# A change to a kernel

A Trainium2 kernel in raw Bass. Each change is traced through the code before it is run; then its result is given, and at the end why.

## The inputs

From the reference program:

~~~python
kernel_name = 'mk_prb_d1_jaxref_r8_89bb92'
~~~

The reference program's inputs, by name, type and shape:

~~~text
L0_attn_x: float32 [1, 2048, 128]
L0_attn_Wq: float32 [128, 128]
L0_attn_bq: float32 [128]
L0_attn_Wk: float32 [128, 128]
L0_attn_bk: float32 [128]
L0_attn_Wv: float32 [128, 128]
L0_attn_bv: float32 [128]
L0_attn_Wo: float32 [128, 128]
L0_attn_bo: float32 [128]
L0_ffn_gate_w: float32 [8, 128]
L0_ffn_lb_bias: float32 [8]
L0_ffn_expert_gate_w: float32 [8, 64, 128]
L0_ffn_expert_up_w: float32 [8, 64, 128]
L0_ffn_expert_down_w: float32 [8, 128, 64]
L0_ffn_shared_gate_w: float32 [128, 128]
L0_ffn_shared_up_w: float32 [128, 128]
L0_ffn_shared_down_w: float32 [128, 128]
~~~

## The kernel

This version passes the check below.

~~~python
from contextlib import ExitStack
import numpy as np
import concourse.bass as bass
from concourse import mybir
ALU = mybir.AluOpType
ACT = mybir.ActivationFunctionType
AX = mybir.AxisListType
F32 = mybir.dt.float32
BF16 = mybir.dt.bfloat16
P = 128
S = 2048
D = 128
H = 16
DK = D // H
PARTS = 3
THREE = PARTS * DK
ROWS = PARTS * THREE
K_DMAS, Q_DMAS = 1, PARTS
KT = S // P
QBLK = 512
QS = QBLK // P
NB = S // QBLK
PER_BLOCK = KT * QS
UNITS = NB * PER_BLOCK
BODY = 2 * QS
PAIRS = KT // 2
EBUF = 8
SCALE = float(1.0 / np.sqrt(DK).astype(np.float32))
LN_EPS = 1e-5
E = 8
I = 64
HT = (E * I + D) // P
TOP_EPS = 1e-8
TT = S // P
C_Q, C_K, C_V, C_O = 0, D, 2 * D, 3 * D
C_R = 4 * D
C_G = C_R + E
C_U = C_G + HT * P
C_ALL = C_U + HT * P
def layer_kernel(nc, x_in, w_in, down_in, cols_in, rows_in, out):
    with ExitStack() as ctx:
        def sb(name, shape, dt=F32):
            return ctx.enter_context(nc.sbuf_tensor(name, shape, dt))
        def ps(name, shape):
            return ctx.enter_context(nc.psum_tensor(name, shape, F32))
        def sem(name):
            return ctx.enter_context(nc.semaphore(name))
        ps_a = ps("scores_a", [P, 4, 512])
        ps_b = ps("scores_b", [P, 2, 512])
        ps_r = ps("reciprocals", [P, 512])
        ps_c = ps("context_bank", [P, 512])
        bank = [ps_a[:, i, :] for i in range(4)] + [ps_b[:, i, :] for i in range(2)] + [
            ps_r[:, :], ps_c[:, :]]
        k_parts_dram = nc.dram_tensor("k_parts", (KT, PARTS, D, P), BF16, kind="Internal").ap()
        q_parts_dram = nc.dram_tensor("q_parts", (KT, PARTS, D, P), BF16, kind="Internal").ap()
        x_sb = sb("x_sb", [P, TT, D])
        ex = sb("ex", [P, EBUF, 2048])
        kf, qf, rest = ex[:, 0, :], ex[:, 1, :], ex[:, 2:4, :]
        xn_flat, xnT = ex[:, 4, :], ex[:, 5, :]
        xn = xn_flat.rearrange("p (t d) -> p t d", d=D)
        rt = ex[:, 6, 0:11 * TT * E].rearrange("p (i t e) -> p i t e", i=11, e=E)
        sel_pat = ex[0:E, 7, 0:E * I].rearrange("p (e i) -> p e i", i=I)
        w_sb = sb("w_sb", [D, C_ALL])
        down_sb = sb("down_sb", [P, HT, D])
        cols_sb = sb("cols_sb", [P, 2])
        rows_sb = sb("rows_sb", [P, 2 * D + E])
        ident = sb("ident", [P, P])
        neg_ident = sb("neg_ident", [P, P], BF16)
        zeros = sb("zeros", [P, P], BF16)
        ones_col = sb("ones_col", [P, 1])
        rank = sb("rank", [P, E])
        stats = sb("stats", [P, TT, 6])
        mv = sb("mv", [P, TT, 2])
        ln_t = sb("ln_t", [P, 6, TT])
        q_parts = sb("q_parts_sb", [P, PARTS, S], BF16)
        k_parts = sb("k_parts_sb", [P, PARTS, S], BF16)
        rs = sb("rs", [P, 6, TT])
        sel = sb("sel", [P, TT, E], BF16)
        route_sums = sb("route_sums", [P, 2 * E])
        wm = sb("wm", [E, 4])
        sel_pat_bf = sb("sel_pat_bf", [E, E * I], BF16)
        selT = sb("selT", [E, S], BF16)
        weight_of = sb("weight_of", [P, HT - 1])
        silu = xn_flat[:, 0:1024].rearrange("p (b n) -> p b n", b=2)
        gu = xn_flat[:, 1024:2048].rearrange("p (b n) -> p b n", b=2)
        hid = sb("hid", [P, 2, HT, 512])
        v_pad = sb("v_pad", [P, KT, 4, 4, 32])
        v_st = sb("v_st", [P, 2, H, 32])
        k_st = sb("k_st", [ROWS, 2, H, P], BF16)
        q_st = sb("q_st", [ROWS, QS, H, P], BF16)
        copies = sb("copies", [P, 5, 512], BF16)
        mx_t = sb("mx_t", [P, 3, 512], BF16)
        mx_h = sb("mx_h", [P, 256], BF16)
        mx = sb("mx", [P, P], BF16)
        ln_z = sb("ln_z", [P, 2, P])
        r0 = sb("r0", [P, 2, P])
        z_copy = sb("z_copy", [P, 2, P])
        sum2 = hid[:, 0, 0:4, :].rearrange("p (b g) n -> p b g n", b=2)
        sum4 = hid[:, 1, 0:2, :]
        ctxT = hid[:, 1, 2, :]
        o_sb = hid[:, 1, 3, :].rearrange("p (t d) -> p t d", d=D)
        s_x = [sem(f"x_loaded{c}") for c in range(4)]
        s_wa = sem("attention_weights_loaded")
        s_wm = sem("mlp_weights_loaded")
        s_rows = sem("rows_loaded")
        s_const = sem("constants_ready")
        s_cst = sem("constants_begun")
        s_vz = sem("v_pad_zeroed")
        s_xbo = sem("x_plus_bo")
        s_dve = sem("dve_step")
        s_std = sem("std_ready")
        s_xn = sem("xn_ready")
        s_xT = sem("xn_transposed")
        s_xnT = sem("xnT_copied")
        s_qk = sem("qk_projected")
        s_qkf = sem("qk_biased")
        s_p0 = sem("part0_ready")
        s_r0 = sem("rest0_ready")
        s_p1 = sem("part1_ready")
        s_p2 = sem("part2_ready")
        s_wk = [sem(f"k_parts_written{c}") for c in range(4)]
        s_wq = [sem(f"q_parts_written{c}") for c in range(4)]
        s_vp = sem("v_projected")
        s_vs = sem("v_scattered")
        s_lg = sem("logits_ready")
        s_lb = sem("biased_logits_ready")
        s_le = sem("logits_exp_ready")
        s_var = sem("variances_ready")
        s_sel = sem("selection_ready")
        s_selT = sem("selection_transposed")
        s_selc = sem("selection_copied")
        s_rs = sem("route_sums_ready")
        s_ws = sem("route_sums_over_tokens")
        s_mw = sem("mean_weights_ready")
        s_wh = sem("weights_per_hidden_row")
        s_gate = sem("gate_ready")
        s_um = sem("up_and_mask_ready")
        s_silu = sem("silu_ready")
        s_g2 = sem("gated_up_ready")
        s_h = sem("hidden_ready")
        s_dn = sem("down_ready")
        s_base = sem("base_ready")
        s_k = [sem(f"keys_staged{i}") for i in range(2)]
        s_v = [sem(f"values_staged{i}") for i in range(2)]
        s_q = [sem(f"queries_staged{i}") for i in range(QS)]
        s_sc = [sem(f"scores_ready{g}") for g in range(4)]
        s_cp = [sem(f"scores_copied{g}") for g in range(4)]
        s_tree = sem("max_tree_step")
        s_m = sem("max_ready")
        s_sub = [sem(f"scores_shifted{g}") for g in range(4)]
        s_e = [sem(f"exp_ready{g}") for g in range(4)]
        s_pair = sem("pair_sums_ready")
        s_quad = sem("quad_sums_ready")
        s_z = sem("z_ready")
        s_ln = sem("ln_z_ready")
        s_zc = sem("z_copied")
        s_rr = sem("rough_reciprocal_ready")
        s_nw = sem("newton_product_ready")
        s_r = sem("reciprocal_ready")
        s_p = sem("probs_ready")
        s_pv = sem("context_added")
        s_ctx = sem("context_copied")
        s_proj = sem("output_projected")
        s_fin = sem("output_ready")
        s_out = sem("output_written")
        CONSTS = 6 + E
        TREE = 4
        def wait(eng, s, value):
            if not isinstance(value, int) or value > 0:
                eng.wait_ge(s, value)
        def bank_of(g, par):
            return 2 * g + par if g < 2 else 2 + g
        def z_bank(par):
            return ps_a[:, 1 - par, :]
        def copy_at(g, par):
            return 2 * g + par if g < 2 else 4
        def qk_bank(c, n):
            return 2 + (2 * c + n) % 6
        def v_bank(c):
            return 4 + c % 4
        def exists(u, low=0):
            return not isinstance(u, int) or low <= u < UNITS
        def blocks(eng, step, block_start=None):
            def body(qb, pair, first):
                u0 = qb * PER_BLOCK + pair * BODY
                for j in range(BODY):
                    step(u0, j, qb, pair, first)
            body(0, 0, True)
            with eng.Fori(1, PAIRS) as pair:
                body(0, pair, False)
            with eng.Fori(1, NB - 1) as qb:
                body(qb, 0, True)
                with eng.Fori(1, PAIRS) as pair:
                    body(qb, pair, False)
            body(NB - 1, 0, True)
            with eng.Fori(1, PAIRS - 1) as pair:
                body(NB - 1, pair, False)
            body(NB - 1, PAIRS - 1, False)
        block = ctx.enter_context(nc.Block())
        @block.sync
        def _(sp):
            for c in range(4):
                sp.dma_start(x_sb[:, 4 * c:4 * c + 4, :],
                             x_in[512 * c:512 * c + 512, :].rearrange("(t p) d -> p t d", p=P)
                             ).then_inc(s_x[c], 16)
            sp.dma_start(down_sb[:, :, :], down_in).then_inc(s_wm, 16)
            for c in range(4):
                for parts, dram, s, n in ((k_parts, k_parts_dram, s_wk, 2 * c + 1),
                                          (q_parts, q_parts_dram, s_wq, 2 * c + 2)):
                    sp.wait_ge(s_p2, n)
                    for i in range(PARTS):
                        sp.dma_start(
                            dram[4 * c:4 * c + 4, i].rearrange("t r n -> r t n"),
                            parts[:, i, 512 * c:512 * c + 512].rearrange("r (t n) -> r t n", n=P)
                        ).then_inc(s[c], 16)
            def parts_of(dram, tile):
                return dram[bass.ds(tile, 1)].rearrange("a i (d h) n -> (a i d) (h n)", d=DK)
            def stage_k(kt, i2):
                sp.dma_start(k_st[:, i2].rearrange("r h n -> r (h n)"),
                             parts_of(k_parts_dram, kt).unsqueeze(0).broadcast_to(
                                 [PARTS, THREE, H * P])).then_inc(s_k[i2], 16)
            def stage_q(qb, s):
                src = parts_of(q_parts_dram, qb * QS + s)
                for i in range(PARTS):
                    sp.dma_start(q_st[THREE * i:THREE * i + THREE, s].rearrange("r h n -> r (h n)"),
                                 src[DK * i:DK * i + DK].unsqueeze(0).broadcast_to([PARTS, DK, H * P])
                                 ).then_inc(s_q[s], 16)
            def stage_v(kt, i2):
                sp.dma_start(v_st[:, i2].rearrange("p h c -> p (h c)"),
                             v_pad[:, bass.ds(kt, 1)].rearrange("p a j i c -> p (a j i c)")
                             ).then_inc(s_v[i2], 16)
            def two_tiles(qb, pair, first):
                for i2 in range(2):
                    kt = 2 * pair + i2
                    u = qb * PER_BLOCK + pair * BODY + i2 * QS
                    wait(sp, s_sc[3], u - QS)
                    stage_k(kt, i2)
                    if first and i2 == 0:
                        for s in range(QS):
                            wait(sp, s_sc[3], u - QS + s + 1)
                            stage_q(qb, s)
                    wait(sp, s_pv, u - QS)
                    stage_v(kt, i2)
            def store(qb):
                sp.wait_ge(s_fin, qb + 1)
                dst = out[bass.ds(qb * QBLK, QBLK), :].rearrange("(t p) d -> p t d", p=P)
                sp.dma_start(dst, o_sb[:, :, :]).then_inc(s_out, 16)
            for c in range(4):
                sp.wait_ge(s_wk[c], 16 * PARTS)
                sp.wait_ge(s_wq[c], 16 * PARTS)
            sp.wait_ge(s_vs, 16)
            two_tiles(0, 0, True)
            with sp.Fori(1, PAIRS) as pair:
                two_tiles(0, pair, False)
            with sp.Fori(1, NB) as qb:
                two_tiles(qb, 0, True)
                store(qb - 1)
                with sp.Fori(1, PAIRS) as pair:
                    two_tiles(qb, pair, False)
            store(NB - 1)
            sp.wait_ge(s_out, 16 * NB)
        @block.gpsimd
        def _(pool):
            pool.memset(ident[:, :], 0.0).then_inc(s_cst, 1)
            pool.memset(neg_ident[:, :], 0.0).then_inc(s_cst, 1)
            pool.memset(sel_pat[:, :, :], 0.0).then_inc(s_cst, 1)
            pool.memset(sel_pat_bf[:, :], 0.0).then_inc(s_cst, 1)
            pool.wait_ge(s_cst, 4)
            pool.affine_select(out=ident[:, :], in_=ident[:, :], compare_op=ALU.not_equal, fill=1.0,
                               base=0, pattern=[[-1, P]], channel_multiplier=1).then_inc(s_const, 1)
            pool.affine_select(out=neg_ident[:, :], in_=neg_ident[:, :], compare_op=ALU.not_equal,
                               fill=-1.0, base=0, pattern=[[-1, P]], channel_multiplier=1
                               ).then_inc(s_const, 1)
            pool.affine_select(out=sel_pat[:, :, :], in_=sel_pat[:, :, :], compare_op=ALU.not_equal,
                               fill=1.0, base=0, pattern=[[-1, E], [0, I]], channel_multiplier=1
                               ).then_inc(s_const, 1)
            pool.affine_select(out=sel_pat_bf[:, :].rearrange("e (b c) -> e b c", c=I),
                               in_=sel_pat_bf[:, :].rearrange("e (b c) -> e b c", c=I),
                               compare_op=ALU.not_equal, fill=1.0, base=0, pattern=[[-1, E], [0, I]],
                               channel_multiplier=1).then_inc(s_const, 1)
            pool.memset(zeros[:, :], 0.0).then_inc(s_const, 1)
            pool.memset(ones_col[:, :], 1.0).then_inc(s_const, 1)
            for e in range(E):
                pool.memset(rank[:, e:e + 1], float(E - e)).then_inc(s_const, 1)
            pool.memset(v_pad[:, :, :, :, :], 0.0).then_inc(s_vz, 1)
            for c in range(4):
                for n, (f, parts) in enumerate(((kf, k_parts), (qf, q_parts))):
                    sl = slice(512 * c, 512 * c + 512)
                    pool.wait_ge(s_p0, 2 * c + n + 1)
                    pool.tensor_tensor(rest[:, n, sl], f[:, sl], parts[:, 0, sl], ALU.subtract
                                       ).then_inc(s_r0, 1)
            for c in range(4):
                for n, parts in enumerate((k_parts, q_parts)):
                    sl = slice(512 * c, 512 * c + 512)
                    pool.wait_ge(s_r0, 2 * c + n + 1)
                    pool.wait_ge(s_p1, 2 * c + n + 1)
                    pool.tensor_tensor(parts[:, 2, sl], rest[:, n, sl], parts[:, 1, sl], ALU.subtract
                                       ).then_inc(s_p2, 1)
            pool.wait_ge(s_xn, 4)
            pool.wait_ge(s_rows, 16)
            pool.tensor_tensor(x_sb[:, :, :], x_sb[:, :, :],
                               rows_sb[:, D:2 * D].unsqueeze(1).broadcast_to([P, TT, D]), ALU.add
                               ).then_inc(s_xbo, 1)
            def step(u0, j, qb, pair, first):
                u = u0 + j
                e = ex[:, j % EBUF, :]
                pool.wait_ge(s_e[2], u + 1)
                pool.wait_ge(s_e[3], u + 1)
                wait(pool, s_quad, u - 1)
                pool.tensor_tensor(sum2[:, j % 2, 0, :], e[:, 1024:1536], e[:, 1536:2048], ALU.add
                                   ).then_inc(s_pair, 1)
                pool.wait_ge(s_e[0], u + 1)
                pool.wait_ge(s_e[1], u + 1)
                pool.tensor_tensor(sum2[:, j % 2, 1, :], e[:, 0:512], e[:, 512:1024], ALU.add
                                   ).then_inc(s_pair, 1)
                pool.wait_ge(s_pair, 2 * u + 2)
                wait(pool, s_z, u - 1)
                pool.tensor_tensor(sum4[:, j % 2, :], sum2[:, j % 2, 0, :], sum2[:, j % 2, 1, :], ALU.add
                                   ).then_inc(s_quad, 1)
            pool.wait_ge(s_dn, 4)
            blocks(pool, step)
        @block.scalar
        def _(act):
            act.dma_start(w_sb[:, 0:C_G], w_in[:, 0:C_G]).then_inc(s_wa, 16)
            act.dma_start(cols_sb[:, :], cols_in).then_inc(s_wa, 16)
            act.dma_start(rows_sb[:, :], rows_in.partition_broadcast(P)).then_inc(s_rows, 16)
            act.dma_start(w_sb[:, C_G:C_ALL], w_in[:, C_G:C_ALL]).then_inc(s_wm, 16)
            act.wait_ge(s_var, 1)
            act.activation(ln_t[:, 1, :], ln_t[:, 0, :], ACT.Sqrt).then_inc(s_std, 1)
            for c in range(4):
                act.wait_ge(s_xT, c + 1)
                act.copy(xnT[:, 512 * c:512 * c + 512], bank[c]).then_inc(s_xnT, 1)
            act.wait_ge(s_lb, 1)
            act.activation(rt[:, 1], rt[:, 0], ACT.Exp, scale=-1.0).then_inc(s_le, 1)
            act.wait_ge(s_wa, 32)
            for c in range(4):
                for n, (f, parts, col) in enumerate(((kf, k_parts, 1), (qf, q_parts, 0))):
                    sl = slice(512 * c, 512 * c + 512)
                    act.wait_ge(s_qk, 2 * c + n + 1)
                    act.activation(f[:, sl], bank[qk_bank(c, n)], ACT.Identity, bias=cols_sb[:, col:col + 1]
                                   ).then_inc(s_qkf, 1)
                    act.wait_ge(s_qkf, 2 * c + n + 1)
                    act.copy(parts[:, 0, sl], f[:, sl]).then_inc(s_p0, 1)
            for c in range(4):
                act.wait_ge(s_selT, c + 1)
                act.activation(selT[:, 512 * c:512 * c + 512], bank[c][0:E], ACT.Identity, scale=-1.0
                               ).then_inc(s_selc, 1)
            for n in range(4 * HT):
                act.wait_ge(s_gate, n + 1)
                if n >= 2:
                    act.wait_ge(s_h, n - 1)
                act.activation(silu[:, n % 2, :], bank[n % 2], ACT.Silu).then_inc(s_silu, 1)
                if n < 8:
                    c, parts = n // 2, (k_parts, q_parts)[n % 2]
                    sl = slice(512 * c, 512 * c + 512)
                    act.wait_ge(s_r0, n + 1)
                    act.copy(parts[:, 1, sl], rest[:, n % 2, sl]).then_inc(s_p1, 1)
            def exp_of(g, u, j):
                act.wait_ge(s_sub[g], u + 1)
                act.activation(ex[:, j % EBUF, 512 * g:512 * g + 512], bank[bank_of(g, j % 2)],
                               ACT.Exp, scale=SCALE).then_inc(s_e[g], 1)
            def copy_of(g, u, par):
                act.wait_ge(s_sc[g], u + 1)
                act.copy(copies[:, copy_at(g, par), :], bank[bank_of(g, par)]).then_inc(s_cp[g], 1)
            def rough_reciprocal(u, par):
                act.wait_ge(s_z, u + 1)
                wait(act, s_r, u - 1)
                z = z_bank(par)[:, 0:P]
                act.activation(ln_z[:, par, :], z, ACT.Ln).then_inc(s_ln, 1)
                act.copy(z_copy[:, par, :], z).then_inc(s_zc, 1)
                act.wait_ge(s_ln, u + 1)
                act.activation(r0[:, par, :], ln_z[:, par, :], ACT.Exp, scale=-1.0).then_inc(s_rr, 1)
            act.preload_act_table_set("natural_log_exp_and_others")
            for g in (0, 1, 2):
                copy_of(g, 0, 0)
            copy_of(1, 1, 1)
            def context_out(uc, qb):
                act.wait_ge(s_pv, uc + 1)
                act.copy(ctxT[:, :], ps_c[:, :]).then_inc(s_ctx, 1)
            def step(u0, j, qb, pair, first):
                u = u0 + j
                wait(act, s_pv, u - EBUF + 1)
                for g in (2, 3):
                    exp_of(g, u, j)
                if exists(u + 1):
                    for g in (2, 0):
                        copy_of(g, u + 1, (j + 1) % 2)
                for g in (0, 1):
                    exp_of(g, u, j)
                if exists(u + 2):
                    copy_of(1, u + 2, j % 2)
                if exists(u - 1):
                    rough_reciprocal(u - 1, (j - 1) % 2)
                if first and j == 3 and not (isinstance(qb, int) and qb == 0):
                    context_out(u - 4, qb - 1)
            blocks(act, step)
            rough_reciprocal(UNITS - 1, 1)
            context_out(UNITS - 1, NB - 1)
        @block.vector
        def _(dve):
            steps = [0]
            def link(ins):
                steps[0] += 1
                ins.then_inc(s_dve, 1)
                dve.wait_ge(s_dve, steps[0])
            def note(ins):
                steps[0] += 1
                ins.then_inc(s_dve, 1)
            for t in range(TT):
                if t % 4 == 0:
                    dve.wait_ge(s_x[t // 4], 16)
                note(dve.bn_stats(stats[:, t, :], x_sb[:, t, :]))
            dve.wait_ge(s_dve, steps[0])
            for t in range(TT):
                note(dve.bn_aggr(mv[:, t, :], stats[:, t, :]))
            dve.wait_ge(s_dve, steps[0])
            dve.tensor_scalar(ln_t[:, 0, :], mv[:, :, 1], LN_EPS, None, ALU.add).then_inc(s_var, 1)
            dve.wait_ge(s_std, 1)
            link(dve.reciprocal(ln_t[:, 2, :], ln_t[:, 1, :]))
            link(dve.tensor_tensor(ln_t[:, 3, :], ln_t[:, 0, :], ln_t[:, 2, :], ALU.mult))
            link(dve.tensor_tensor(ln_t[:, 4, :], ln_t[:, 3, :], ln_t[:, 1, :], ALU.add))
            link(dve.reciprocal(ln_t[:, 5, :], ln_t[:, 4, :]))
            link(dve.tensor_scalar(ln_t[:, 2, :], ln_t[:, 5, :], 2.0, None, ALU.mult))
            for t in range(TT):
                ins = dve.tensor_scalar(xn[:, t, :], x_sb[:, t, :], mv[:, t, 0:1], ln_t[:, 2, t:t + 1],
                                        ALU.subtract, ALU.mult)
                if t % 4 == 3:
                    ins.then_inc(s_xn, 1)
            dve.wait_ge(s_lg, 1)
            dve.wait_ge(s_rows, 16)
            dve.wait_ge(s_const, CONSTS)
            logits = bank[0][:, 0:TT * E].rearrange("p (t e) -> p t e", e=E)
            dve.tensor_tensor(rt[:, 0], logits,
                              rows_sb[:, 2 * D:2 * D + E].unsqueeze(1).broadcast_to([P, TT, E]),
                              ALU.add).then_inc(s_lb, 1)
            dve.wait_ge(s_le, 1)
            link(dve.tensor_scalar(rt[:, 2], rt[:, 1], 1.0, None, ALU.add))
            link(dve.reciprocal(rt[:, 3], rt[:, 2]))
            rank_b = rank[:, :].unsqueeze(1).broadcast_to([P, TT, E])
            def over_experts(v):
                return v.unsqueeze(2).broadcast_to([P, TT, E])
            def top(scores, best, hot, t0, k0):
                link(dve.tensor_reduce(best, scores, AX.X, ALU.max))
                link(dve.tensor_tensor(rt[:, t0], scores, over_experts(best), ALU.is_ge))
                link(dve.tensor_tensor(rt[:, t0 + 1], rt[:, t0], rank_b, ALU.mult))
                link(dve.tensor_reduce(rs[:, k0], rt[:, t0 + 1], AX.X, ALU.max))
                link(dve.tensor_tensor(hot, rt[:, t0 + 1], over_experts(rs[:, k0]), ALU.is_equal))
            top(rt[:, 3], rs[:, 0], rt[:, 6], 4, 2)
            link(dve.scalar_tensor_tensor(rt[:, 7], rt[:, 6], -4.0, rt[:, 3], ALU.mult, ALU.add))
            top(rt[:, 7], rs[:, 1], rt[:, 10], 8, 3)
            dve.tensor_tensor(sel[:, :, :], rt[:, 6], rt[:, 10], ALU.add).then_inc(s_sel, 1)
            dve.wait_ge(s_vz, 1)
            for c in range(4):
                dve.wait_ge(s_vp, c + 1)
                src = bank[v_bank(c)].rearrange("p (t j i d) -> p t j i d", t=4, j=4, i=4)
                bias = rows_sb[:, 0:D].rearrange("p (j i d) -> p j i d", j=4, i=4)
                for i in range(4):
                    dve.tensor_tensor(v_pad[:, 4 * c:4 * c + 4, :, i, DK * i:DK * i + DK],
                                      src[:, :, :, i, :],
                                      bias[:, :, i, :].unsqueeze(1).broadcast_to([P, 4, 4, DK]),
                                      ALU.add).then_inc(s_vs, 1)
            link(dve.scalar_tensor_tensor(rs[:, 4], rs[:, 0], TOP_EPS, rs[:, 1], ALU.add, ALU.add))
            link(dve.reciprocal(rs[:, 5], rs[:, 4]))
            link(dve.tensor_tensor(rs[:, 2], rs[:, 0], rs[:, 5], ALU.mult))
            link(dve.tensor_tensor(rs[:, 3], rs[:, 1], rs[:, 5], ALU.mult))
            link(dve.tensor_tensor(rt[:, 4], rt[:, 6], over_experts(rs[:, 2]), ALU.mult))
            link(dve.tensor_tensor(rt[:, 5], rt[:, 10], over_experts(rs[:, 3]), ALU.mult))
            link(dve.tensor_tensor(rt[:, 8], rt[:, 4], rt[:, 5], ALU.add))
            dve.wait_ge(s_sel, 1)
            dve.tensor_reduce(route_sums[:, 0:E], rt[:, 8].rearrange("p t e -> p e t"),
                              AX.X, ALU.add).then_inc(s_rs, 1)
            dve.tensor_reduce(route_sums[:, E:2 * E], sel[:, :, :].rearrange("p t e -> p e t"),
                              AX.X, ALU.add).then_inc(s_rs, 1)
            dve.wait_ge(s_ws, 1)
            link(dve.tensor_scalar(wm[:, 0:1], bank[7][0:E, 1:2], 1.0, None, ALU.max))
            link(dve.reciprocal(wm[:, 1:2], wm[:, 0:1]))
            dve.tensor_tensor(wm[:, 2:3], bank[7][0:E, 0:1], wm[:, 1:2], ALU.mult).then_inc(s_mw, 1)
            dve.wait_ge(s_wh, 1)
            link(dve.tensor_copy(weight_of[:, :], bank[7][:, 8:8 + HT - 1]))
            for c in range(4):
                if c >= 2:
                    dve.wait_ge(s_dn, c - 1)
                for p in range(HT):
                    n = HT * c + p
                    dve.wait_ge(s_silu, n + 1)
                    dve.wait_ge(s_um, n + 1)
                    routed = p < HT - 1
                    dst = gu[:, n % 2, :] if routed else hid[:, c % 2, p, :]
                    ins = dve.tensor_tensor(dst, silu[:, n % 2, :], bank[2 + n % 2], ALU.mult)
                    ins.then_inc(s_g2 if routed else s_h, 1)
                    if routed:
                        dve.wait_ge(s_g2, (HT - 1) * c + p + 1)
                        dve.scalar_tensor_tensor(hid[:, c % 2, p, :], gu[:, n % 2, :],
                                                 weight_of[:, p:p + 1], bank[4 + n % 2],
                                                 ALU.mult, ALU.mult).then_inc(s_h, 1)
                if c == 1:
                    dve.wait_ge(s_xbo, 1)
                if c >= 1:
                    dve.wait_ge(s_dn, c)
                    dve.tensor_tensor(
                        x_sb[:, 4 * (c - 1):4 * c, :].rearrange("p t d -> p (t d)"),
                        x_sb[:, 4 * (c - 1):4 * c, :].rearrange("p t d -> p (t d)"),
                        bank[6 + (c - 1) % 2], ALU.add).then_inc(s_base, 1)
            def tree(u, k, dst, a, b):
                if k > 1:
                    dve.wait_ge(s_tree, TREE * u + k - 1)
                dve.tensor_tensor(dst, a, b, ALU.max).then_inc(s_tree, 1)
            def max_0_7(u, par):
                dve.wait_ge(s_cp[0], u + 1)
                dve.wait_ge(s_cp[1], u + 1)
                tree(u, 1, mx_t[:, 0, :], copies[:, copy_at(0, par), :], copies[:, copy_at(1, par), :])
            def max_8_11(u):
                dve.wait_ge(s_cp[2], u + 1)
                tree(u, 2, mx_t[:, 1, :], mx_t[:, 0, :], copies[:, copy_at(2, 0), :])
            def max_12_15(u):
                dve.wait_ge(s_sc[3], u + 1)
                tree(u, 3, mx_t[:, 2, :], mx_t[:, 1, :], bank[bank_of(3, 0)])
            def max_half(u):
                tree(u, 4, mx_h[:, :], mx_t[:, 2, 0:256], mx_t[:, 2, 256:512])
            def max_one(u):
                dve.wait_ge(s_tree, TREE * (u + 1))
                dve.tensor_tensor(mx[:, :], mx_h[:, 0:128], mx_h[:, 128:256], ALU.max
                                  ).then_inc(s_m, 1)
            def newton_product(u, par):
                dve.wait_ge(s_rr, u + 1)
                dve.wait_ge(s_zc, u + 1)
                wait(dve, s_r, u)
                dve.scalar_tensor_tensor(ps_r[:, 2 * P:3 * P], z_copy[:, par, :], -1.0, r0[:, par, :],
                                         ALU.mult, ALU.mult).then_inc(s_nw, 1)
            def reciprocal(u, par):
                dve.wait_ge(s_nw, u + 1)
                wait(dve, s_p, u - 1)
                dve.scalar_tensor_tensor(ps_r[:, P * par:P * par + P], ps_r[:, 2 * P:3 * P], 2.0, r0[:, par, :],
                                         ALU.add, ALU.mult).then_inc(s_r, 1)
            def probabilities(u, j):
                r = ps_r[:, P * (j % 2):P * (j % 2) + P].unsqueeze(1).broadcast_to([P, H, P])
                wait(dve, s_r, u + 1)
                e = ex[:, j % EBUF, :].rearrange("p (h n) -> p h n", n=P)
                dve.tensor_tensor(e, e, r, ALU.mult).then_inc(s_p, 1)
            def finish(qb, par):
                dve.wait_ge(s_proj, qb + 1)
                wait(dve, s_out, 16 * qb)
                rows = x_sb[:, bass.ds(qb * QS, QS), :].rearrange("p t d -> p (t d)")
                dve.tensor_tensor(o_sb[:, :, :].rearrange("p t d -> p (t d)"), rows, z_bank(par),
                                  ALU.add).then_inc(s_fin, 1)
            max_0_7(0, 0)
            max_8_11(0)
            max_12_15(0)
            max_half(0)
            max_one(0)
            dve.wait_ge(s_dn, 4)
            dve.tensor_tensor(x_sb[:, 12:16, :].rearrange("p t d -> p (t d)"),
                              x_sb[:, 12:16, :].rearrange("p t d -> p (t d)"),
                              bank[7], ALU.add).then_inc(s_base, 1)
            def step(u0, j, qb, pair, first):
                u = u0 + j
                if exists(u - 3):
                    probabilities(u - 3, j - 3)
                if first and j == 4 and not (isinstance(qb, int) and qb == 0):
                    finish(qb - 1, 0)
                if exists(u + 1):
                    max_0_7(u + 1, (j + 1) % 2)
                    max_8_11(u + 1)
                if exists(u - 2):
                    newton_product(u - 2, j % 2)
                if exists(u + 1):
                    max_12_15(u + 1)
                if exists(u - 2):
                    reciprocal(u - 2, j % 2)
                if exists(u + 1):
                    max_half(u + 1)
                    max_one(u + 1)
            blocks(dve, step)
            for u in (UNITS - 3, UNITS - 2, UNITS - 1):
                if u > UNITS - 3:
                    newton_product(u, u % 2)
                    reciprocal(u, u % 2)
                probabilities(u, u)
            finish(NB - 1, 1)
        @block.tensor
        def _(pe):
            pe.wait_ge(s_const, 1)
            for c in range(4):
                pe.wait_ge(s_xn, c + 1)
                for t in range(4):
                    ins = pe.transpose(bank[c][:, P * t:P * t + P], xn[:, 4 * c + t, :], ident[:, :])
                ins.then_inc(s_xT, 1)
            pe.wait_ge(s_wm, 32)
            pe.wait_ge(s_xnT, 4)
            for t in range(TT):
                ins = pe.matmul(bank[0][:, E * t:E * t + E], xnT[:, P * t:P * t + P],
                                w_sb[:, C_R:C_R + E], start=True, stop=True)
            ins.then_inc(s_lg, 1)
            pe.wait_ge(s_wa, 32)
            for c in range(4):
                for n, col in enumerate((C_K, C_Q)):
                    if 2 * c + n >= 6:
                        pe.wait_ge(s_qkf, 2 * c + n - 5)
                    pe.matmul(bank[qk_bank(c, n)], w_sb[:, col:col + D], xnT[:, 512 * c:512 * c + 512],
                              start=True, stop=True).then_inc(s_qk, 1)
            for c in range(4):
                pe.wait_ge(s_qkf, 3 + c)
                for t in range(4):
                    ins = pe.matmul(bank[v_bank(c)][:, P * t:P * t + P],
                                    xnT[:, P * (4 * c + t):P * (4 * c + t) + P],
                                    w_sb[:, C_V:C_V + D], start=True, stop=True)
                ins.then_inc(s_vp, 1)
            pe.wait_ge(s_sel, 1)
            pe.wait_ge(s_qkf, 8)
            for c in range(4):
                for t in range(4):
                    ins = pe.matmul(bank[c][0:E, P * t:P * t + P], sel[:, 4 * c + t, :],
                                    neg_ident[:, :], start=True, stop=True)
                ins.then_inc(s_selT, 1)
            pe.wait_ge(s_rs, 2)
            pe.wait_ge(s_vs, 16)
            pe.wait_ge(s_const, CONSTS)
            for k in range(2):
                ins = pe.matmul(bank[7][0:E, k:k + 1], route_sums[:, E * k:E * k + E], ones_col[:, :],
                                start=True, stop=True)
            ins.then_inc(s_ws, 1)
            pe.wait_ge(s_selc, 4)
            pe.wait_ge(s_qkf, 8)
            def down(c):
                pe.wait_ge(s_h, HT * (c + 1))
                if c >= 2:
                    pe.wait_ge(s_base, c - 1)
                for t in range(4):
                    for p in range(HT):
                        ins = pe.matmul(bank[6 + c % 2][:, P * t:P * t + P],
                                        hid[:, c % 2, p, P * t:P * t + P], down_sb[:, p, :],
                                        start=(p == 0), stop=(p == HT - 1))
                ins.then_inc(s_dn, 1)
            for c in range(4):
                for p in range(HT):
                    n = HT * c + p
                    if n >= 2:
                        pe.wait_ge(s_silu, n - 1)
                    tok = xnT[:, 512 * c:512 * c + 512]
                    pe.matmul(bank[n % 2], w_sb[:, C_G + P * p:C_G + P * p + P], tok,
                              start=True, stop=True).then_inc(s_gate, 1)
                    if n >= 2:
                        pe.wait_ge(s_h, n - 1)
                    if p < HT - 1:
                        pe.matmul(bank[4 + n % 2], sel_pat_bf[:, P * p:P * p + P],
                                  selT[:, 512 * c:512 * c + 512], start=True, stop=True)
                    pe.matmul(bank[2 + n % 2], w_sb[:, C_U + P * p:C_U + P * p + P], tok,
                              start=True, stop=True).then_inc(s_um, 1)
                    if n == 0:
                        pe.wait_ge(s_mw, 1)
                        for i in range(HT - 1):
                            ins = pe.matmul(bank[7][:, 8 + i:9 + i],
                                            sel_pat[:, :, :].rearrange("e b c -> e (b c)")[:, P * i:P * i + P],
                                            wm[:, 2:3], start=True, stop=True)
                        ins.then_inc(s_wh, 1)
                if c >= 1:
                    down(c - 1)
            def scores(k, g):
                dst = bank[bank_of(g, k % 2)]
                for i in range(4):
                    ins = pe.matmul(dst[:, P * i:P * i + P], k_st[:, (k // QS) % 2, 4 * g + i, :],
                                    q_st[:, k % QS, 4 * g + i, :],
                                    start=(i == 0), stop=True, skip_group_check=True)
                ins.then_inc(s_sc[g], 1)
            def scores_a(u0, j, du, qb, pair, g=0):
                k = j + du
                u = u0 + k
                if k % QS == 0:
                    tiles = (u // BODY) + 1 if isinstance(u, int) else \
                        qb * PAIRS + pair + (1 if k >= BODY else 0) + 1
                    pe.wait_ge(s_k[(k // QS) % 2], 16 * K_DMAS * tiles)
                if isinstance(u, int):
                    if u % PER_BLOCK < QS:
                        pe.wait_ge(s_q[k % QS], 16 * Q_DMAS * (u // PER_BLOCK + 1))
                elif k >= BODY:
                    pe.wait_ge(s_q[k % QS], 16 * Q_DMAS * (qb + (pair + 1) // PAIRS + 1))
                elif isinstance(pair, int) and k < QS:
                    pe.wait_ge(s_q[k % QS], 16 * Q_DMAS * (qb + 1))
                scores(k, g)
            def shift(u, j):
                m = mx[:, :].unsqueeze(1).broadcast_to([P, 4, P])
                pe.wait_ge(s_m, u + 1)
                for g in (2, 0, 3, 1):
                    pe.matmul(bank[bank_of(g, j % 2)].rearrange("p (h n) -> p h n", n=P),
                              neg_ident[:, :], m, start=False, stop=True, skip_group_check=True
                              ).then_inc(s_sub[g], 1)
            def context(u, k, opens, qb, pair, part):
                if part == 0:
                    pe.wait_ge(s_p, u + 1)
                if part == 0 and k % QS == 0:
                    if isinstance(u, int):
                        pe.wait_ge(s_v[(k // QS) % 2], 16 * (u // BODY + 1))
                    else:
                        pe.wait_ge(s_v[(k // QS) % 2], 16 * (qb * PAIRS + pair + (-1 if k < 0 else 0) + 1))
                if opens and part == 0 and isinstance(u, int) and u == 0:
                    pe.wait_ge(s_base, 4)
                if opens and part == 0:
                    wait(pe, s_ctx, qb)
                    pe.matmul(ps_c[:, :], zeros[:, :], neg_ident[:, :].unsqueeze(1).broadcast_to(
                        [P, 4, P]), start=True, stop=True, skip_group_check=True)
                s = k % QS
                for i in (2 * part, 2 * part + 1):
                    for jj in range(4):
                        h = 4 * jj + i
                        ins = pe.matmul(ps_c[32 * jj:32 * jj + 32, P * s:P * s + P],
                                        v_st[:, (k // QS) % 2, h, :],
                                        ex[:, k % EBUF, P * h:P * h + P],
                                        start=False, stop=True, skip_group_check=True)
                if part:
                    ins.then_inc(s_pv, 1)
            def z_sum(u, k):
                pe.wait_ge(s_quad, u + 1)
                if exists(u + 1):
                    pe.wait_ge(s_e[0], u + 2)
                for h in range(4):
                    ins = pe.matmul(z_bank(k % 2)[:, 0:P], ident[:, :],
                                    sum4[:, k % 2, P * h:P * h + P], start=(h == 0), stop=(h == 3))
                ins.then_inc(s_z, 1)
            def project(qb, par):
                pe.wait_ge(s_ctx, qb + 1)
                for t in range(QS):
                    ins = pe.matmul(z_bank(par)[:, P * t:P * t + P], ctxT[:, P * t:P * t + P],
                                    w_sb[:, C_O:C_O + D], start=True, stop=True)
                ins.then_inc(s_proj, 1)
            pe.wait_ge(s_h, 4 * HT)
            scores_a(0, 0, 0, 0, 0)
            for g in (1, 2, 3):
                scores(0, g)
            scores_a(0, 0, 1, 0, 0, 1)
            down(3)
            def step(u0, j, qb, pair, first):
                u = u0 + j
                later = first and not (isinstance(qb, int) and qb == 0)
                shift(u, j)
                if exists(u + 1):
                    wait(pe, s_zc, u - 1)
                    wait(pe, s_ln, u - 1)
                    if later and j == 4:
                        pe.wait_ge(s_fin, qb)
                    scores(j + 1, 0)
                    for g in (2, 3):
                        pe.wait_ge(s_e[g], u + 1)
                        scores(j + 1, g)
                if exists(u - 4):
                    context(u - 4, j - 4, first and j == 4, qb, pair, 0)
                if exists(u - 1):
                    z_sum(u - 1, j - 1)
                if exists(u - 4):
                    context(u - 4, j - 4, first and j == 4, qb, pair, 1)
                if exists(u + 2):
                    pe.wait_ge(s_e[1], u + 1)
                    scores_a(u0, j, 2, qb, pair, 1)
                if later and j == 3:
                    pe.wait_ge(s_zc, u)
                    pe.wait_ge(s_ln, u)
                    project(qb - 1, 0)
            blocks(pe, step)
            z_sum(UNITS - 1, BODY - 1)
            for n in (4, 3, 2, 1):
                for part in range(2):
                    context(UNITS - n, BODY - n, False, NB - 1, PAIRS - 1, part)
            pe.wait_ge(s_zc, UNITS)
            pe.wait_ge(s_ln, UNITS)
            project(NB - 1, 1)
def kernel(**inputs):
    import concourse.bacc as bacc
    from concourse.bass_utils import run_bass_kernel_spmd
    a = {n.removeprefix("L0_"): np.asarray(v) for n, v in inputs.items()}
    def by_dim(w):
        return w.reshape(-1, H, DK).swapaxes(1, 2).reshape(-1, D)
    w = np.concatenate([
        by_dim(a["attn_Wq"].T), by_dim(a["attn_Wk"].T), a["attn_Wv"].T, a["attn_Wo"].T,
        a["ffn_gate_w"].T,
        a["ffn_expert_gate_w"].reshape(E * I, D).T, a["ffn_shared_gate_w"].T,
        a["ffn_expert_up_w"].reshape(E * I, D).T, a["ffn_shared_up_w"].T], axis=1)
    down = np.concatenate([a["ffn_expert_down_w"].swapaxes(1, 2).reshape(E * I, D),
                           a["ffn_shared_down_w"].T], axis=0)
    arrays = {
        "x": np.ascontiguousarray(a["attn_x"].reshape(S, D)),
        "w": np.ascontiguousarray(w),
        "down": np.ascontiguousarray(down.reshape(HT, P, D).swapaxes(0, 1)),
        "cols": np.ascontiguousarray(np.concatenate(
            [by_dim(a["attn_bq"]), by_dim(a["attn_bk"])], axis=0).T),
        "rows": np.concatenate([a["attn_bv"], a["attn_bo"], a["ffn_lb_bias"]]),
    }
    nc = bacc.Bacc("TRN2", target_bir_lowering=False, num_devices=1)
    args = [nc.dram_tensor(n, v.shape, mybir.dt.from_np(v.dtype), kind="ExternalInput").ap()
            for n, v in arrays.items()]
    out = nc.dram_tensor("out", (S, D), F32, kind="ExternalOutput").ap()
    layer_kernel(nc, *args, out)
    r = run_bass_kernel_spmd(nc, [arrays], core_ids=[0])
    return r.results[0]["out"].reshape(1, S, D)
~~~

## The check

Each version is built for the chip and then run in the instruction-level simulator with its race detector on. The run must end, and the outputs must be finite and agree with the reference within bounds. A version can fail by a data race, a semaphore race, a deadlock, NaN or inf, wrong values, a read of memory that it has not written, or a refusal by the build. The simulator fills memory that was never written with NaN and refuses most reads of bytes that still belong to an earlier tile.

## Change 1, to the kernel above

~~~diff
--- before.py
+++ after.py
@@ -233,11 +233,11 @@
                 for i2 in range(2):
                     kt = 2 * pair + i2
                     u = qb * PER_BLOCK + pair * BODY + i2 * QS
-                    wait(sp, s_sc[3], u - QS)
+                    wait(sp, s_sc[0], u - QS)
                     stage_k(kt, i2)
                     if first and i2 == 0:
                         for s in range(QS):
-                            wait(sp, s_sc[3], u - QS + s + 1)
+                            wait(sp, s_sc[0], u - QS + s + 1)
                             stage_q(qb, s)
                     wait(sp, s_pv, u - QS)
                     stage_v(kt, i2)
@@ -362,12 +362,13 @@
             def copy_of(g, u, par):
                 act.wait_ge(s_sc[g], u + 1)
                 act.copy(copies[:, copy_at(g, par), :], bank[bank_of(g, par)]).then_inc(s_cp[g], 1)
-            def rough_reciprocal(u, par):
+            def log_z(u, par):
                 act.wait_ge(s_z, u + 1)
                 wait(act, s_r, u - 1)
                 z = z_bank(par)[:, 0:P]
                 act.activation(ln_z[:, par, :], z, ACT.Ln).then_inc(s_ln, 1)
                 act.copy(z_copy[:, par, :], z).then_inc(s_zc, 1)
+            def rough_reciprocal(u, par):
                 act.wait_ge(s_ln, u + 1)
                 act.activation(r0[:, par, :], ln_z[:, par, :], ACT.Exp, scale=-1.0).then_inc(s_rr, 1)
             act.preload_act_table_set("natural_log_exp_and_others")
@@ -382,19 +383,24 @@
                 wait(act, s_pv, u - EBUF + 1)
                 for g in (2, 3):
                     exp_of(g, u, j)
+                if exists(u - 2):
+                    log_z(u - 2, j % 2)
                 if exists(u + 1):
-                    for g in (2, 0):
-                        copy_of(g, u + 1, (j + 1) % 2)
+                    copy_of(2, u + 1, (j + 1) % 2)
+                if exists(u - 2):
+                    rough_reciprocal(u - 2, j % 2)
+                if exists(u + 1):
+                    copy_of(0, u + 1, (j + 1) % 2)
                 for g in (0, 1):
                     exp_of(g, u, j)
                 if exists(u + 2):
                     copy_of(1, u + 2, j % 2)
-                if exists(u - 1):
-                    rough_reciprocal(u - 1, (j - 1) % 2)
                 if first and j == 3 and not (isinstance(qb, int) and qb == 0):
                     context_out(u - 4, qb - 1)
             blocks(act, step)
-            rough_reciprocal(UNITS - 1, 1)
+            for u in (UNITS - 2, UNITS - 1):
+                log_z(u, u % 2)
+                rough_reciprocal(u, u % 2)
             context_out(UNITS - 1, NB - 1)
         @block.vector
         def _(dve):
@@ -733,27 +739,24 @@
                 later = first and not (isinstance(qb, int) and qb == 0)
                 shift(u, j)
                 if exists(u + 1):
+                    for g in (2, 3):
+                        pe.wait_ge(s_e[g], u + 1)
+                        scores(j + 1, g)
                     wait(pe, s_zc, u - 1)
                     wait(pe, s_ln, u - 1)
                     if later and j == 4:
+                        pe.wait_ge(s_ctx, qb)
+                        project(qb - 1, 0)
                         pe.wait_ge(s_fin, qb)
                     scores(j + 1, 0)
-                    for g in (2, 3):
-                        pe.wait_ge(s_e[g], u + 1)
-                        scores(j + 1, g)
                 if exists(u - 4):
-                    context(u - 4, j - 4, first and j == 4, qb, pair, 0)
+                    for part in range(2):
+                        context(u - 4, j - 4, first and j == 4, qb, pair, part)
                 if exists(u - 1):
                     z_sum(u - 1, j - 1)
-                if exists(u - 4):
-                    context(u - 4, j - 4, first and j == 4, qb, pair, 1)
                 if exists(u + 2):
                     pe.wait_ge(s_e[1], u + 1)
                     scores_a(u0, j, 2, qb, pair, 1)
-                if later and j == 3:
-                    pe.wait_ge(s_zc, u)
-                    pe.wait_ge(s_ln, u)
-                    project(qb - 1, 0)
             blocks(pe, step)
             z_sum(UNITS - 1, BODY - 1)
             for n in (4, 3, 2, 1):
~~~

### Trace

1. The hunks, in order.
- SP `two_tiles`: the gates before `stage_k` and `stage_q` move from `s_sc[3]` to `s_sc[0]`, with the same values. Buffers: `k_st`, `q_st`.
- ACT: `rough_reciprocal` is split into `log_z` (reads the z bank, writes `ln_z` and `z_copy`) and the Exp into `r0`.
- ACT `step`: both halves now serve unit u-2 instead of u-1, placed around `copy_of(2, u+1)`. The tail runs units 254 and 255.
- PE `step`: scores g=2,3 move ahead of g=0. `project` moves from j==3 to j==4, ahead of `s_fin`. The two context parts become adjacent, ahead of `z_sum`.

2. SP gate: does `s_sc[0] >= n` still say that all reads of units below n are over? In a step PE now issues g=2, g=3, then `scores(j + 1, 0)`. Group 1 of unit u+1 was issued by `scores_a` one step earlier, so g=0 is the last group of a unit. By the Trainium skill's TensorE page, matmuls complete in program order. The exception is the prologue, where unit 0 runs 0,1,2,3. The first positive gate is pair 1, u=8: `s_sc[0] >= 4`. That is set in step 2 and so stands after all of units 0..3 (g=1 of unit 3 was in step 1). In the passing order g=3 was last, so the swap matches the reorder.

3. `stage_q` at qb=1: u=64, gates 61..64. `q_st[0]` was last read by unit 60, whose g=0 is count 61. PE first needs the new slot 0 in step 62 (`scores_a` for unit 64); count 61 arrives in step 59. Slot 3 needs count 64 from step 62 and is read in step 65. `stage_k(kt, 1)` gates on 64, also step 62, with `s_pv >= 60` ahead of it for `stage_v` (context(59), step 63). PE needs that key tile in step 66. No circle here.

4. Location of z: `z_bank(par)` is bank 1-par. z of unit u-2 and scores g=0 of unit u+1 share bank (u+1)%2. Can the later read by ACT be overwritten? Before `scores(j + 1, 0)` PE waits `s_zc` and `s_ln` at u-1, covering units 0..u-2. ACT performs `log_z(u-2)` in step u, so this edge is exactly sufficient. For u=2: z(0) is in bank 1, `scores(3,0)` goes to bank 1, and the wait is 1, met by log_z(0).

5. Early trips without a positive wait: in step 1, `scores(2,0)` overwrites bank 0, where exp g=0 of unit 0 reads. Step 0 ended with `pe.wait_ge(s_e[1], u + 1)`, and that exp follows exp g=0 on ACT. The Trainium skill calls the ScalarE queue strict FIFO. Moreover step 1 now waits `s_e[2] >= 2` first, later still on ACT. z(0) in step 1 goes to bank 1 after `s_e[0] >= 2`, the last reader of unit 1 there.

6. End: at u=255 `exists(u + 1)` is false, so PE skips the `s_zc` wait. z_sum(255) after the loop writes bank 0, where z(253) lies, and ACT reads z(253) only in step 255. Is that unordered? z_sum(255) itself waits only `s_quad >= 256`. However, z_sum(254), earlier on PE, waits `s_e[0] >= 256`: the exp g=0 of unit 255, issued on ACT after both reads of log_z(253). With ACT's FIFO the reads are over. z(254) sits in bank 1, apart, and is read in the tail. The last `project(NB - 1, 1)` writes bank 0 after `s_zc` and `s_ln` at 256.

7. ACT buffers: `log_z(u-2)` overwrites `ln_z`, `z_copy` of unit u-4. It waits `s_r >= u-3`, so reciprocal(u-4), and the newton product before it on DVE, are done. `r0` is overwritten after that same wait in program order. The Exp reads `ln_z` after `s_ln >= u-1`. Parity `j % 2` equals that of u-2 in every body, as bases are multiples of 8.

8. Deadlock in a middle step u. PE: shift(u) needs `s_m` u+1, from DVE step u-1. ACT: exp 2,3 then release PE's g=2,3. log_z(u-2) needs z_sum(u-2), in PE step u-1, and reciprocal(u-4), in DVE step u-2. copy_of(2,u+1) needs `scores(u+1,2)`, which PE issues before its `s_zc` wait; rough_reciprocal(u-2) follows. PE then issues g=0, copy_of(0) runs, then exp 0,1. DVE: probabilities(u-3) needs reciprocal(u-3), DVE step u-1; max_0_7(u+1) needs copy 0, which comes after the rough reciprocal on ACT; newton_product(u-2) therefore finds `s_rr` u-1 already coming. PE context(u-4) needs probabilities(u-4), DVE step u-1. z_sum(u-1) needs pool step u-1 and exp 0 of u. `scores_a` needs exp 1 of u, and copy_of(1,u+2) follows. Pool step u needs z_sum(u-2). All edges point backwards or to an already issued instruction.

9. `project` at j==4, u=u0+4: bank 1. Its former z, unit u0+2, is covered by `s_zc`, `s_ln >= u0+3`, the same numbers as the removed waits at j==3. Scores g=0 of u0+3 in bank 1 were consumed before z_sum(u0+2) could write. `s_ctx >= qb` comes from context_out at the end of ACT step u0+3, which needs `s_pv >= u0`: context(u0-1), PE step u0+3, now issued with both parts. copy_of(1,u0+5) ahead of it needs PE's last scores of step u0+3. No cycle.

10. DVE `finish` in step j==4 waits `s_proj` before max_0_7. Does project depend on DVE step 4? Its `s_zc` needs log_z(u0+2), hence `s_r >= u0+1`, DVE step u0+2; exp 2,3 need shift(u0+4), with `s_m` from DVE step u0+3. No. `finish` reads bank 1, then `s_fin` lets `scores(5,0)` write it; ACT meanwhile uses other banks. SP's store follows `s_pv >= u0` and `s_sc[0] >= u0`, both earlier.

11. PSUM bits: project, z_sum and scores each open the bank with start; between `scores(u+1,0)` and shift(u+1) only z_sum(u-1) is issued to a g=0 bank, the other parity's. The accumulation of the max onto the scores stays intact. `ps_c` is opened at j==4 after `s_ctx`, and the parts only sit closer together.

12. Tail: ACT step 255 covers unit 253, the tail 254 and 255. log_z(255) needs reciprocal(253), DVE step 255. DVE's tail does newton for 254 and 255 and probabilities for 253..255, matching `s_rr` counts 255 and 256. PE's last contexts need `s_p` 253..256. Each unit is served once; `s_zc` and `s_ln` reach 256. In-place probabilities still follow pool's reads through `s_r`, `s_rr`, `s_z`, `s_quad`.

13. No fault survives. The riskiest access is z_sum(255) into bank 0 after the skipped `s_zc` wait, closed by `s_e[0] >= 256` in z_sum(254). The forecast is a pass, with the remaining doubt in how the race detector credits ACT order there.

Verdict before the run: it passes the check (chance of passing: 89 in 100).

### Result

The version passed the check.

## Why change 1 passed

A near version failed with a data race:

~~~text
RaceCondition: Single-core race (core 0)
WRITE(k_st) without proper synchronization with prior op READ(k_st) which is PE instruction #291, but this WRITE is only synchronized with PE instructions through #290. The current op is SDMA packets on HWDGE queue of SP (qSPDynamicHW) engines 0,1,2 (#45 on engine 0).
Prior Instruction I-4941 :  PE Matmult wait:S[ln_z_ready]>=1 out=[dt.float32@scores_a_set+512:[[2048, 128], [1, 128]]] in=[dt.bfloat16@q_st_set+6144:[[8192, 72], [1, 128]], dt.bfloat16@k_st_set:[[4096, 72], [1, 128]]] start_tensor_calc=True stop_tensor_calc=True tile_size=(128, 128) tile_position=(0, 0) 
[cut]
~~~

From that version to this one:

~~~diff
--- before.py
+++ after.py
@@ -234,9 +234,9 @@
                     kt = 2 * pair + i2
                     u = qb * PER_BLOCK + pair * BODY + i2 * QS
-                    wait(sp, s_sc[3], u - QS)
+                    wait(sp, s_sc[0], u - QS)
                     stage_k(kt, i2)
                     if first and i2 == 0:
                         for s in range(QS):
-                            wait(sp, s_sc[3], u - QS + s + 1)
+                            wait(sp, s_sc[0], u - QS + s + 1)
                             stage_q(qb, s)
                     wait(sp, s_pv, u - QS)
~~~

The change makes g=0 the last score group that PE issues for every unit after unit 0, whose groups the prologue issues in the order 0, 1, 2, 3: g=1 comes a step earlier from `scores_a`, then g=2 and g=3, then `scores(j + 1, 0)`. SP must gate the overwrite of `k_st` and `q_st` on that last group, and `wait(sp, s_sc[0], u - QS)` for `k_st` and `wait(sp, s_sc[0], u - QS + s + 1)` for `q_st` do so. The Trainium skill states that matmuls complete in program order, so the g=0 increment covers the other three groups.

The near version kept `s_sc[3]`. Its message names the read: output `scores_a_set+512` is bank 1, `q_st_set+6144` is slot 3 head 0 (2048 elements per slot), `k_st_set` is slot 0 head 0, and the wait is `ln_z_ready` at 1. That is the first matmul of g=0 of unit 3, issued in step 2. The SP write is likely `stage_k` for u=8, whose gate value is 4. `s_sc[3]` at 4 is reached by PE #290, the last matmul before the blamed #291, so the g=0 reads are unordered with the write.

In the kernel before the change the same `s_sc[3]` gate was sound, because g=3 followed g=0 there. The deciding rule, that a buffer's release must wait on its last reader, comes from the code and the message.

On a chip. No chip run of this version is shown, and a pass in the simulator leaves that open.

The trace in hindsight. The forecast was right. Step 2 decided it: it names g=0 as the last group issued and finds `s_sc[0] >= 4` standing after all reads of units 0 to 3, which is the very pair that the near version's message blames. Step 13 ranks z_sum(255) as riskiest; its closing line holds, since z_sum(254) waits `s_e[0]` at 256. Steps 5 and 6 lean on ACT's strict FIFO for completed reads; the result settles that for the checker only.

To carry over. When a change reorders the matmul groups that read a staged buffer, check that the DMA refilling the buffer waits on the semaphore of the group now issued last.
